# A change to a kernel

A Trainium2 kernel in raw Bass. Each change is traced through the code before it is run; then its result is given, and at the end why.

## The inputs

From the reference program:

~~~python
kernel_name = 'mk_vit_tower_cls_d1_tok_img768_r4_4bf7af'
~~~

The reference program's inputs, by name, type and shape:

~~~text
x: float32 [4, 3, 64, 64]
cls_tok: float32 [1, 1, 192]
L0_tok_W0: float32 [64, 48]
L0_tok_b0: float32 [64]
L0_tok_W1: float32 [64, 192]
L0_tok_b1: float32 [64]
L0_tok_W2: float32 [64, 768]
L0_tok_b2: float32 [64]
L0_tok_Wf: float32 [192, 192]
L0_tok_bf: float32 [192]
L0_tok_idx0: int32 [4096]
L0_tok_idx1: int32 [1024]
L0_tok_idx2: int32 [256]
L0_attn_w_qkv: float32 [192, 576]
L0_attn_w_proj: float32 [192, 192]
L0_attn_b_proj: float32 [192]
L0_ffn_router_w: float32 [192, 8]
L0_ffn_router_b: float32 [8]
L0_ffn_w1: float32 [8, 192, 512]
L0_ffn_w2: float32 [8, 192, 512]
L0_ffn_w3: float32 [8, 512, 192]
~~~

## The kernel

This version passes the check below. Parts that the changes do not touch are left out, as marked.

~~~python
from contextlib import ExitStack
import concourse.bass as bass
from concourse import mybir
ALU = mybir.AluOpType
ACT = mybir.ActivationFunctionType
AX_X = mybir.AxisListType.X
F32 = mybir.dt.float32
BF16 = mybir.dt.bfloat16
I32 = mybir.dt.int32
U32 = mybir.dt.uint32
B = 4
GRID = 64
CH = 3
GP = 16
N = GRID * GRID // GP
S = N + 1
C = 192
KH = C // 2
EMB = 64
H = 8
D = C // H
HG = 4
G = H // HG
HP = 32
GH = HG * D
P = 128
HALVES = N // P
TILES = B * HALVES + 1
CLS = TILES - 1
E = 8
HID = 512
HC = HID // P
ROW = C + 4
REG = (B * S + P - 1) // P * P
SLOTS = (B * S + E * (P - 1)) // P
STEPS = 4
assert (SLOTS - 3) % STEPS == 0
PAD_ROW = E * REG
NO_ROW = 1 << 20
EPS = 1e-5
SCALE = float(D) ** -0.5
G1 = 2
G2 = 8
N1, N2 = N // 4, N // 16
V0, V1, V2 = CH, CH * 4, CH * 16
L0, L1, L2 = GP * V0, GP * V1, GP * V2
GATHERS = GP // G2 + GP // G1 + HALVES * GP
COL1 = GP // G2
COL0 = COL1 + GP // G1
K_ID = 0
K_I1 = K_ID + P
K_MQ = K_I1 + 2 * HALVES * P
K_M8 = K_MQ + HG
K_SEL = K_M8 + G * H
K_E = K_SEL + G * P
K_BASE = K_E + E
K_TRI = K_BASE + E
K_ONE = K_TRI + P
K_J = K_ONE + P
NJ = REG // P
K_LE = K_J + E * NJ
K_S = K_LE + E * E
K_S128 = K_S + SLOTS * E
K_END = K_S128 + SLOTS
def build(nc, pix0, pix1, pix2, idx, lw, wft, lb, bf, cls_tok, wqkv, wproj, bproj, rw, rb, w1, w2, w3,
          consts, interp2, out):
    with ExitStack() as ctx:
        def sb(name, shape, dt=F32):
            return ctx.enter_context(nc.sbuf_tensor(name, shape, dt))
        area = sb("area", [P, 2 * H * HALVES * S])
        def carve(at, *shape):
            n = 1
            for size in shape[1:]:
                n *= size
            names = " ".join("abcd"[:len(shape) - 1])
            sizes = dict(zip("abcd", shape[1:]))
            return area[0:shape[0], at:at + n].rearrange(f"p ({names}) -> p {names}", **sizes), at + n
        def sem(name):
            return ctx.enter_context(nc.semaphore(name))
        scratch = nc.dram_tensor("routed_rows", (PAD_ROW + P, ROW), F32, kind="Internal").ap()
        psum = ctx.enter_context(nc.psum_tensor("psum", [P, 8, 512], F32))
        bank = [psum[:, i, :] for i in range(8)]
        k = sb("k", [P, K_END])
        ident = k[:, K_ID:K_ID + P]
        idx_sb = sb("idx_sb", [P, GATHERS], I32)
        lw_sb, at = carve(0, EMB, L0 + L1 + L2)
        wft_sb, at = carve(at, EMB, 3, C)
# ... lines 88 to 138 left out
        rpt = sb("rpt", [P, 2, S])
        part = sb("part", [P, S])
        ot = sb("ot", [P, B, G, S])
        rpc = sb("rpc", [P, 2, G, 2])
        rows = sb("rows", [P, TILES, ROW])
        h1 = rows[:, :, 0:C]
        rows_i = rows[:, :, :].bitcast(I32)
        stat2 = sb("stat2", [P, 2, 6])
        vare = sb("vare", [P, TILES])
        xn2 = sb("xn2", [P, 2, C])
        xt2 = sb("xt2", [KH, 2, 2, P])
        logits = sb("logits", [P, 2, E])
        top = sb("top", [P, 2, E])
        topi = sb("topi", [P, 2, E], U32)
        ntop = sb("ntop", [P, 2])
        prob_e = sb("prob_e", [P, 2, E])
        prob_s = sb("prob_s", [P, 2])
        chosen = sb("chosen", [P, TILES, E], BF16)
        place = sb("place", [P, 2, E])
        place2 = sb("place2", [P, 2, E])
        pos = sb("pos", [P, TILES])
        pos_i = sb("pos_i", [P, TILES], I32)
        empty = sb("empty", [P, 1, ROW])
        slot_f = sb("slot_f", [1, 2, SLOTS])
        slot_g = sb("slot_g", [1, SLOTS])
        slot_i = sb("slot_i", [1, 2, SLOTS], I32)
        xs, at = carve(0, P, SLOTS * ROW)
        xs_i = xs[:, :].bitcast(I32)
        xn3, at = carve(at, P, C)
        xt3, at = carve(at, KH, 2, P)
        gate, at = carve(at, P, HID)
        hid, at = carve(at, P, HID)
        hid_t, at = carve(at, P, HC, P)
        o_bf = sb("o_bf", [P, C], BF16)
        y, at = carve(at, P, C)
        y_row = sb("y_row", [P, 1], U32)
        nt, at = carve(at, 1, E * NJ + 6 * E)
        upto, at = carve(at, 1, E * E + E)
        le, at = carve(at, 1, SLOTS * E)
        wle, at = carve(at, 1, SLOTS * E)
        idx_in, lw_in, wft_in, k_in, int2_in, small_in, wqkv_in, attn_w_in, rout_w_in = (
            sem(n) for n in ("idx_in", "lw_in", "wft_in", "k_in", "int2_in", "small_in", "wqkv_in", "attn_w_in",
                             "rout_w_in"))
        w_in = [sem(f"w{e}_in") for e in range(E)]
        px2_in, px1_in = sem("px2_in"), sem("px1_in")
        px0_in = [sem(f"px0_in{i}") for i in range(HALVES)]
        px2_by_image, px1_by_image, px0_by_image = sem("px2_by_image"), sem("px1_by_image"), sem("px0_by_image")
        prep = sem("prep")
        consts_bf, lb_ready = sem("consts_bf"), sem("lb_ready")
        cw_mm, cw_ev = sem("cw_mm"), sem("cw_ev")
        clsn, cls_t, cls_ev, vcls_mm, vcls_ev = (sem(n) for n in ("clsn", "cls_t", "cls_ev", "vcls_mm", "vcls_ev"))
# ... lines 190 to 205 left out
        lg_mm, lg_ready, ntop_ready, pexp_ready, prob_ready, chosen_ready, rank_mm, place_ready, pos_ready = (
            sem(n) for n in ("lg_mm", "lg_ready", "ntop_ready", "pexp_ready", "prob_ready", "chosen_ready", "rank_mm",
                             "place_ready", "pos_ready"))
        row_ids, empty_ready, empty_out, row_out, cnt_mm, slots_ready = (
            sem(n) for n in ("row_ids", "empty_ready", "empty_out", "row_out", "cnt_mm", "slots_ready"))
        xs_in, xn3_ready, xt3_t, xt3_ev, up_mm, gate_ready, hid_ready, hid_t_t, hid_t_ev, down_mm, obf_ready, y_ready = (
            sem(n) for n in ("xs_in", "xn3_ready", "xt3_t", "xt3_ev", "up_mm", "gate_ready", "hid_ready", "hid_t_t",
                             "hid_t_ev", "down_mm", "obf_ready", "y_ready"))
        y_out, dve_done, h1_ready = (sem(n) for n in ("y_out", "dve_done", "h1_ready"))
        block = ctx.enter_context(nc.Block())
        MISC = (6, 7)
        HEADS = B * H
        PLAN = []
        for b in range(B):
            prev, nxt = b > 0, b + 1 < B
            PLAN += [
                [("ct", b)] + [("rk", b - 2)] * (b > 1),
                [("f", G * b - 1)] * prev + [("q", G * (b + 1))] * nxt,
                [("k", G * (b + 1))] * nxt,
                [("pj", b - 1)] * prev,
                [("q", G * (b + 1) + 1)] * nxt,
                [("f", G * b)] + [("k", G * (b + 1) + 1)] * nxt,
                [("cs", b + 1)] * nxt + [("xr", b - 1)] * prev,
                [("lg", b - 1)] * prev,
            ]
        PLAN += [[("rk", B - 2)], [("f", G * B - 1)], [],
                 [(kind, b) for kind in ("pj", "xr", "lg", "rk") for b in (B - 1, B)] + [("cn", 0)]]
        TURN_LAG = 2
        VALUES_LAG = 6
        FIRST = [(kind, g) for g in range(G) for kind in ("q", "k")] + [("cs", 0)]
        SPARE = {task: bank[MISC[i % 2]] for i, task in enumerate(FIRST + sum(PLAN, []))}
        def after_slots(eng, signal, s, each=1):
            if not (isinstance(s, int) and s == 0):
                eng.wait_ge(signal, s * each)
        @block.sync
        def _(sp):
            sp.dma_start(idx_sb[:, :], idx).then_inc(idx_in, 16)
            sp.dma_start(lw_sb[:, :], lw).then_inc(lw_in, 16)
            sp.dma_start(wft_sb[:, :, :], wft).then_inc(wft_in, 16)
            sp.dma_start(tok_l[L0:P, :, :, :].rearrange("p b h n -> p (b h n)"), interp2).then_inc(int2_in, 16)
            sp.dma_start(wqkv_sb[:, :, :], wqkv.rearrange("(p t) n -> p t n", t=2)).then_inc(wqkv_in, 16)
            sp.dma_start(wproj_sb[:, :, :], wproj).then_inc(attn_w_in, 16)
            sp.dma_start(rw_sb[:, :, :], rw.rearrange("(p t) n -> p t n", t=2)).then_inc(rout_w_in, 16)
            sp.dma_start(rb_sb[:, :], rb.broadcast_to([P, E])).then_inc(rout_w_in, 16)
            sp.wait_ge(empty_ready, 1)
            sp.wait_ge(px0_in[1], 16 * GP)
            for e in range(E):
                sp.dma_start(scratch[e * REG:(e + 1) * REG, :].rearrange("(p t) c -> p t c", p=P),
                             empty[:, :, :].broadcast_to([P, REG // P, ROW])).then_inc(empty_out, 16)
            sp.dma_start(scratch[PAD_ROW:PAD_ROW + P, :], empty[:, 0, :]).then_inc(empty_out, 16)
            for e in range(E):
                for i, w in enumerate((w1, w2)):
                    at = (2 * e + i) * 2 * HID
                    sp.dma_start(w12_sb[:, at:at + 2 * HID],
                                 w[e].rearrange("(p t) n -> p (t n)", t=2)).then_inc(w_in[e], 16)
                sp.dma_start(w3_sb[:, e * HC * C:(e + 1) * HC * C],
                             w3[e].rearrange("(p t) n -> p (t n)", t=HC)).then_inc(w_in[e], 16)
            sp.wait_ge(slots_ready, 1)
            sp.wait_ge(row_out, 16 * TILES)
            def load_slot(s):
                first = sp.value_load(slot_i[0:1, 1, bass.ds(s, 1)], min_val=0, max_val=PAD_ROW)
                after_slots(sp, xs_in, s, 16)
                sp.dma_start(xs[:, bass.ds(s * ROW, ROW)], scratch[bass.ds(first, P), :]).then_inc(xs_in, 16)
            load_slot(0)
            with sp.Fori(1, SLOTS) as s:
                load_slot(s)
        def tiles(b):
            return (HALVES * b, HALVES, P) if b < B else (CLS, 1, B)
        @block.gpsimd
        def _(pool):
            def gather(dst, src, col, signal):
                pool.indirect_dma_start(
                    out=dst, out_offset=None, in_=src,
                    in_offset=bass.IndirectOffsetOnAxis(ap=idx_sb[:, col:col + 1].bitcast(U32), axis=0),
                ).then_inc(signal, 16)
            def inverse_deviation(dst, var, n, signal):
                pool.tensor_tensor(dst, var, half_neg[:, 0:n][0:dst.shape[0]], ALU.pow).then_inc(signal, 1)
            pool.wait_ge(idx_in, 16)
            for g in range(GP // G2):
                gather(px2[:, g, :], pix2, g, px2_in)
            for g in range(GP // G1):
                gather(px1[:, g, :], pix1, COL1 + g, px1_in)
            pool.wait_ge(prep, 2)
            pool.wait_ge(var1_ready, 1)
            inverse_deviation(rstd1[0:B, CLS:TILES], mv1[0:B, CLS, 1:2], 1, rstd1_ready)
            for g in range(GP):
                gather(px0[:, g, :], pix0, COL0 + g, px0_in[0])
            for g in range(GP):
                if g == 13:
                    pool.wait_ge(var1_ready, 2)
                    inverse_deviation(rstd1[:, 0:B], mv1[:, 0:B, 1], B, rstd1_ready)
                gather(px0[:, GP + g, :], pix0, COL0 + GP + g, px0_in[1])
            pool.iota(rows_i[:, 0:CLS, C + 3], [[S, B], [P, HALVES]], base=1,
                      channel_multiplier=1).then_inc(row_ids, 1)
            pool.iota(rows_i[0:B, CLS, C + 3:C + 4], [[0, 1]], base=0, channel_multiplier=S).then_inc(row_ids, 1)
            pool.wait_ge(var1_ready, 3)
            inverse_deviation(rstd1[:, B:2 * B], mv1[:, B:2 * B, 1], B, rstd1_ready)
            def scatter(t, n):
                pool.indirect_dma_start(
                    out=scratch, out_offset=bass.IndirectOffsetOnAxis(ap=pos_i[0:n, t:t + 1].bitcast(U32), axis=0),
                    in_=rows[0:n, t, :], in_offset=None).then_inc(row_out, 16)
            def row_deviations(b):
                pool.wait_ge(var2_ready, b + 1)
                t, n, m = tiles(b)
                inverse_deviation(rows[0:m, t:t + n, C + 1], vare[0:m, t:t + n], n, rstd2_ready)
            def send_rows(b):
                t, n, m = tiles(b)
                pool.wait_ge(pos_ready, b + 1)
                pool.wait_ge(rstd2_ready, b + 1)
                pool.wait_ge(row_ids, 2)
                if b == 0:
                    pool.wait_ge(empty_out, 16 * (E + 1))
                for i in range(n):
                    scatter(t + i, m)
            def spread_queries(n):
                b, g = divmod(n, G)
                pool.wait_ge(q_in, n + 1)
                if b >= 2:
                    pool.wait_ge(sc_mm, H * (b - 1))
                for h in range(HG):
                    pool.tensor_scalar(q_head[:, b % 2, g, h, :], q_sb[:, 0:N], k[0:GH, K_MQ + h:K_MQ + h + 1], None,
                                       ALU.mult).then_inc(q_ev, 1)
            work = {"q": spread_queries, "pj": row_deviations, "rk": send_rows}
            for kind, n in FIRST + sum(PLAN, []):
                if kind in work:
                    work[kind](n)
            for s in range(SLOTS):
                pool.wait_ge(y_ready, s + 1)
                pool.indirect_dma_start(out=out, out_offset=bass.IndirectOffsetOnAxis(ap=y_row[:, 0:1], axis=0),
                                        in_=y[:, :], in_offset=None, bounds_check=B * S - 1,
                                        oob_is_err=False).then_inc(y_out, 16)
            pool.wait_ge(y_out, 16 * SLOTS)
        def probs_in(eng, hh):
            eng.wait_ge(pt_dve, (hh + 2) // 2)
            if hh >= 1:
                eng.wait_ge(pt_act, (hh + 1) // 2)
        @block.tensor
        def _(pe):
            def mm(dst, lhs, rhs, first, last):
                return pe.matmul(dst, lhs, rhs, start=first, stop=last)
            pe.wait_ge(lw_in, 16)
            pe.wait_ge(wft_in, 16)
            rounds = [[(0, L0, 0)], [(L0 + (L1 // G1) * g, L1 // G1, 1) for g in range(G1)]]
            rounds += [[(L0 + L1 + (L2 // G2) * g, L2 // G2, 2) for g in (j, j + 1)] for j in range(0, G2, 2)]
            for r, work in enumerate(rounds):
                if r >= 2:
                    pe.wait_ge(cw_ev, r - 1)
                for i, (at, m, level) in enumerate(work):
                    last = mm(bank[MISC[r % 2]][0:m, i * C:(i + 1) * C], lw_sb[:, at:at + m], wft_sb[:, level, :],
                              True, True)
                last.then_inc(cw_mm, 1)
            pe.wait_ge(k_in, 16)
            pe.wait_ge(clsn, 1)
            for t in range(2):
                last = pe.transpose(bank[5][0:KH, t * B:(t + 1) * B], xn1c[:, t:C:2], ident[0:B, 0:B])
            last.then_inc(cls_t, 1)
            pe.wait_ge(cls_ev, 1)
# ... lines 363 to 433 left out
            def queries_or_keys(kind, n, dst):
                b, g = divmod(n, G)
                at = (0 if kind == "q" else C) + g * GH
                for t in range(2):
                    last = mm(dst[0:GH, 0:S], wqkv_sb[:, t, at:at + GH], xt1[:, t, b, :], t == 0, t == 1)
                last.then_inc(q_mm if kind == "q" else k_mm, 1)
            def class_scores(b, dst):
                pe.wait_ge(qc_ev, G * (b + 1))
                pe.wait_ge(k_ev, G * (b + 1))
                for g in range(G):
                    last = mm(dst[0:H, 0:S], q_cls[:, b % 2, g, :], k_sb[:, b % 2, g, :], g == 0, g == G - 1)
                last.then_inc(csc_mm, 1)
            def class_turn(b, dst):
                pe.wait_ge(crp_ready, b + 1)
                for i in range(HALVES):
                    pe.transpose(dst[:, i * H:(i + 1) * H], probs_c[:, i * P:(i + 1) * P], ident[0:H, 0:H])
                for g in range(G):
                    last = mm(dst[:, 32 + 2 * g:34 + 2 * g], k[0:H, K_SEL + g * P:K_SEL + (g + 1) * P], rp_c[:, :],
                              True, True)
                last.then_inc(cp_t, 1)
            def scores(hh):
                b, h = divmod(hh, H)
                pe.wait_ge(q_ev, hh + 1)
                if h % HG == 0:
                    pe.wait_ge(k_ev, hh // HG + 1)
                if hh >= 2:
                    pe.wait_ge(exp_ready, 2 * (hh - 1))
                for i in range(HALVES):
                    last = mm(bank[2 * (hh % 2) + i][:, 0:S], q_head[:, b % 2, h // HG, h % HG, i * P:(i + 1) * P],
                              k_sb[:, b % 2, h // HG, :], True, True)
                last.then_inc(sc_mm, 1)
            def turn_probs(hh):
                h = hh % H
                pe.wait_ge(exp_ready, 2 * (hh + 1))
                if hh:
                    probs_in(pe, hh - 1)
                for i in range(HALVES):
                    for j in range(HALVES):
                        last = pe.transpose(bank[5][:, (j * HALVES + i) * P:(j * HALVES + i + 1) * P],
                                            probs[:, h, i, j * P:(j + 1) * P], ident)
                last.then_inc(p_t, 1)
# ... lines 475 to 487 left out
            def factors(n, dst):
                pe.wait_ge(rp_rows_ready, n + 1)
                for w in range(2):
                    for i in range(HALVES):
                        at = (w * HALVES + i) * P
                        last = pe.transpose(dst[:, at:at + P], rp_rows[:, w, i, :], ident)
                last.then_inc(rp_t, 1)
            def project(b, dst):
                if b < B:
                    pe.wait_ge(ot_ready, G * (b + 1))
                n = HALVES if b < B else 1
                for i in range(n):
                    for g in range(G):
                        lhs, m = (ot[:, b, g, i * P:(i + 1) * P], P) if b < B else (ot[:, :, g, N], B)
                        last = mm(dst[0:m, i * C:(i + 1) * C], lhs, wproj_sb[:, g, :], g == 0, g == G - 1)
                last.then_inc(proj_mm, 1)
            def turn_rows(b, dst):
                _, n, m = tiles(b)
                pe.wait_ge(xn2_ready, b + 1)
                for i in range(n):
                    for t in range(2):
                        last = pe.transpose(dst[0:KH, (i * 2 + t) * P:(i * 2 + t) * P + m], xn2[0:m, i, t:C:2],
                                            ident[0:m, 0:m])
                last.then_inc(xt2_t, 1)
            def route(b, dst):
                _, n, m = tiles(b)
                pe.wait_ge(xt2_ev, b + 1)
                for i in range(n):
                    for t in range(2):
                        last = mm(dst[0:m, i * E:(i + 1) * E], xt2[:, i, t, 0:m], rw_sb[:, t, :], t == 0, t == 1)
                last.then_inc(lg_mm, 1)
            def rank(b, dst):
                t0, n, m = tiles(b)
                pe.wait_ge(chosen_ready, b + 1)
                for i in range(n):
                    for before in range(t0 + i):
                        mm(dst[0:m, i * E:(i + 1) * E], one_bf[:, 0:m], chosen[:, before, :], before == 0, False)
                    last = mm(dst[0:m, i * E:(i + 1) * E], tri_bf[0:m, 0:m], chosen[0:m, t0 + i, :], t0 + i == 0, True)
                last.then_inc(rank_mm, 1)
            def count(_, dst):
                for t in range(TILES):
                    m = P if t < CLS else B
                    last = mm(dst[0:1, 0:E], one_bf[0:m, 0:1], chosen[0:m, t, :], t == 0, t == TILES - 1)
                last.then_inc(cnt_mm, 1)
            work = {
                "q": (lambda n, dst: queries_or_keys("q", n, dst), q_in), "k": (lambda n, dst: queries_or_keys("k", n, dst), k_ev),
                "cs": (class_scores, cexp_ready), "ct": (class_turn, cp_ev), "f": (factors, rp_ev),
                "pj": (project, h2_ready), "xr": (turn_rows, xt2_ev), "lg": (route, lg_ready), "rk": (rank, place_ready),
                "cn": (count, slots_ready),
            }
            last_turns = []
            def spare(kind, n):
                if len(last_turns) >= 2:
                    before, m = last_turns[-2]
                    pe.wait_ge(work[before][1], m + 1)
                last_turns.append((kind, n))
                work[kind][0](n, SPARE[kind, n])
            pe.wait_ge(rout_w_in, 16 * 2)
            pe.wait_ge(attn_w_in, 16 * 2)
            pe.wait_ge(consts_bf, 2)
            pe.wait_ge(v_ev, 2 * B)
            for task in FIRST:
                spare(*task)
            for hh in range(len(PLAN)):
                if hh < HEADS:
                    scores(hh)
                if TURN_LAG <= hh < HEADS + TURN_LAG:
                    turn_probs(hh - TURN_LAG)
                if hh >= VALUES_LAG and (hh - VALUES_LAG) % HG == 0:
                    values((hh - VALUES_LAG) // HG)
                for task in PLAN[hh]:
                    spare(*task)
            def slot_turn(s):
                pe.wait_ge(xn3_ready, s + 1)
                for t in range(2):
                    last = pe.transpose(bank[2][0:KH, t * P:(t + 1) * P], xn3[:, t:C:2], ident)
                last.then_inc(xt3_t, 1)
            def slot_up(s):
                e = pe.value_load(slot_i[0:1, 0, bass.ds(s, 1)], min_val=0, max_val=E - 1)
                pe.wait_ge(xt3_ev, s + 1)
                for i in range(2):
                    for t in range(2):
                        last = mm(bank[i][:, :], xt3[:, t, :],
                                  w12_sb[:, bass.ds(e * (4 * HID) + (i * 2 + t) * HID, HID)], t == 0, t == 1)
                last.then_inc(up_mm, 1)
            def slot_down(s):
                e = pe.value_load(slot_i[0:1, 0, bass.ds(s, 1)], min_val=0, max_val=E - 1)
                pe.wait_ge(hid_t_ev, s + 1)
                after_slots(pe, obf_ready, s)
                for c in range(HC):
                    last = mm(bank[4][:, 0:C], hid_t[:, c, :], w3_sb[:, bass.ds(e * (HC * C) + c * C, C)],
                              c == 0, c == HC - 1)
                last.then_inc(down_mm, 1)
            def slot_turn_hidden(s):
                pe.wait_ge(hid_ready, s + 1)
                for c in range(HC):
                    last = pe.transpose(bank[3][:, c * P:(c + 1) * P], hid[:, c:HID:HC], ident)
                last.then_inc(hid_t_t, 1)
            pe.wait_ge(slots_ready, 1)
            for e in range(E):
                pe.wait_ge(w_in[e], 16 * 3)
            slot_turn(0)
            slot_up(0)
            slot_turn(1)
            slot_turn_hidden(0)
            def slot_step(s):
                slot_up(s)
                slot_turn(s + 1)
                slot_down(s - 1)
                slot_turn_hidden(s)
            slot_step(1)
            with pe.Fori(0, (SLOTS - 3) // STEPS) as turn:
                for step in range(STEPS):
                    slot_step(turn * STEPS + 2 + step)
            slot_up(SLOTS - 1)
            slot_down(SLOTS - 2)
            slot_turn_hidden(SLOTS - 1)
            slot_down(SLOTS - 1)
        @block.scalar
        def _(act):
            act.dma_start(k[:, :], consts).then_inc(k_in, 16)
            act.dma_start(cls_x[:, :], cls_tok.broadcast_to([B, C])).then_inc(small_in, 16)
            act.dma_start(bf_sb[:, :], bf).then_inc(small_in, 16)
            act.dma_start(lb_sb[:, :], lb).then_inc(small_in, 16)
            act.dma_start(bproj_sb[:, :], bproj.broadcast_to([P, C])).then_inc(attn_w_in, 16)
            def copy(dst, src):
                return act.activation(dst, src, ACT.Copy)
            act.wait_ge(prep, 1)
            act.wait_ge(cw_mm, 1)
            copy(tok_r[0:L0, :], bank[MISC[0]][0:L0, 0:C]).then_inc(cw_ev, 1)
            act.wait_ge(cw_mm, 2)
            copy(c1[:, :, :], bank[MISC[1]][0:L1 // G1, 0:2 * C].rearrange("p (g c) -> p g c", g=2)).then_inc(cw_ev, 1)
            for j in range(G2 // 2):
                act.wait_ge(cw_mm, 3 + j)
                copy(c2[:, 2 * j:2 * j + 2, :],
                     bank[MISC[j % 2]][0:L2 // G2, 0:2 * C].rearrange("p (g c) -> p g c", g=2)).then_inc(cw_ev, 1)
            act.wait_ge(f2_mm, 1)
            copy(tok_r[EMB:P, :], bank[4][EMB:P, 0:C]).then_inc(f2_ev, 1)
            act.wait_ge(f1_mm, 1)
            copy(f1[:, :, :], bank[4][:, 0:2 * C].rearrange("p (g c) -> p g c", g=2)).then_inc(f1_ev, 1)
            act.wait_ge(prep, 5)
            def rows_turned(half, b):
                act.wait_ge(xt1_t, half * B + b + 1)
                copy(xt1[:, :, b, half * P:(half + 1) * P],
                     bank[MISC[b % 2]][0:KH, 0:2 * P].rearrange("p (t n) -> p t n", t=2)).then_inc(xt1_ev, 1)
            def values_made(half, b):
                act.wait_ge(v_mm, half * B + b + 1)
                copy(v_sb[:, b, half, :, 0:D],
                     bank[4 + b % 2][:, 0:C].rearrange("p (h d) -> p h d", h=H)).then_inc(v_ev, 1)
# ... lines 637 to 642 left out
            def queries(n, src):
                act.wait_ge(q_mm, n + 1)
                if n:
                    act.wait_ge(q_ev, HG * n)
                    act.wait_ge(qc_ev, n)
                act.activation(q_sb[:, :], src[0:GH, 0:S], ACT.Copy, scale=SCALE).then_inc(q_in, 1)
            def exps(hh):
                h = hh % H
                act.wait_ge(max_ready, hh + 1)
                if hh >= H:
                    act.wait_ge(p_t, hh - H + 1)
                    act.wait_ge(rp_ready, hh // HG - 1)
                for i in range(HALVES):
                    act.activation(probs[:, h, i, :], bank[2 * (hh % 2) + i][:, 0:S], ACT.Exp,
                                   bias=nmax[:, h, i:i + 1], accum_out=den[:, h, i:i + 1]).then_inc(exp_ready, 1)
            def turned_probs(hh):
                h = hh % H
                act.wait_ge(p_t, hh + 1)
                if hh >= H:
                    act.wait_ge(pv_mm, hh // HG - G + 1)
                copy(pt[:, h, :, 0:N], bank[5][:, :].rearrange("p (j n) -> p j n", j=2)).then_inc(pt_act, 1)
            def class_exps(b, src):
                act.wait_ge(cmax_ready, b + 1)
                if b:
                    act.wait_ge(cp_t, b)
                act.activation(probs_c[:, :], src[0:H, 0:S], ACT.Exp, bias=nmax_c[:, :],
                               accum_out=den_c[:, :]).then_inc(cexp_ready, 1)
            def factors(n, src):
                act.wait_ge(rp_t, n + 1)
                if n:
                    act.wait_ge(ot_ready, n)
                copy(rpt[:, :, 0:N], src[:, :].rearrange("p (w n) -> p w n", w=2)).then_inc(rp_ev, 1)
            def turned_rows(b, src):
                _, n, m = tiles(b)
                act.wait_ge(xt2_t, b + 1)
                if b:
                    act.wait_ge(lg_mm, b)
                src = src[0:KH, :].rearrange("p (i t n) -> p i t n", i=2, t=2)
                copy(xt2[:, 0:n, :, 0:m], src[:, 0:n, :, 0:m]).then_inc(xt2_ev, 1)
            def route_exps(b, _):
                _, n, m = tiles(b)
                act.wait_ge(ntop_ready, b + 1)
                if b:
                    act.wait_ge(prob_ready, b)
                for i in range(n):
                    act.activation(prob_e[0:m, i, :], logits[0:m, i, :], ACT.Exp, bias=ntop[0:m, i:i + 1],
                                   accum_out=prob_s[0:m, i:i + 1]).then_inc(pexp_ready, 1)
            work = {"q": queries, "cs": class_exps, "f": factors, "xr": turned_rows, "rk": route_exps}
            def tasks(plan):
                for kind, n in plan:
                    if kind in work:
                        work[kind](n, SPARE[kind, n])
            act.wait_ge(k_in, 16)
            tasks(FIRST)
            for hh in range(len(PLAN)):
                if hh < HEADS:
                    exps(hh)
                if TURN_LAG <= hh < HEADS + TURN_LAG and hh % 2 == 1:
                    turned_probs(hh - TURN_LAG)
                tasks(PLAN[hh])
            def slot_turned(s):
                act.wait_ge(xt3_t, s + 1)
                copy(xt3[:, :, :], bank[2][0:KH, 0:2 * P].rearrange("p (t n) -> p t n", t=2)).then_inc(xt3_ev, 1)
            def slot_gate(s):
                act.wait_ge(up_mm, s + 1)
                act.activation(gate[:, :], bank[0][:, :], ACT.Silu).then_inc(gate_ready, 1)
            def slot_result(s):
                act.wait_ge(down_mm, s + 1)
                after_slots(act, y_ready, s)
                copy(o_bf[:, :], bank[4][:, 0:C]).then_inc(obf_ready, 1)
            def slot_turned_hidden(s):
                act.wait_ge(hid_t_t, s + 1)
                copy(hid_t[:, :, :], bank[3][:, :].rearrange("p (c n) -> p c n", c=HC)).then_inc(hid_t_ev, 1)
            slot_turned(0)
            slot_gate(0)
            slot_turned(1)
            slot_turned_hidden(0)
            def slot_step(s):
                slot_gate(s)
                slot_turned(s + 1)
                slot_result(s - 1)
                slot_turned_hidden(s)
            slot_step(1)
            with act.Fori(0, (SLOTS - 3) // STEPS) as turn:
                for step in range(STEPS):
                    slot_step(turn * STEPS + 2 + step)
            slot_gate(SLOTS - 1)
            slot_result(SLOTS - 2)
            slot_turned_hidden(SLOTS - 1)
            slot_result(SLOTS - 1)
        @block.vector
        def _(dve):
            done = [0]
            def then(ins):
                done[0] += 1
                ins.then_inc(dve_done, 1)
                dve.wait_ge(dve_done, done[0])
            dve.memset(tok_r[:, :], 0.0).then_inc(prep, 1)
            dve.memset(half_neg[:, :], -0.5).then_inc(prep, 1)
            then(dve.memset(empty[:, :, :], 0.0))
            dve.memset(empty[:, :, C + 3:C + 4].bitcast(I32), NO_ROW).then_inc(empty_ready, 1)
            then(dve.memset(wv_pad[:, :, :, :], 0.0))
            dve.wait_ge(wqkv_in, 16)
            dve.memset(nmax[:, :, :], 0.0).then_inc(prep, 1)
            dve.tensor_copy(wv_pad[:, :, :, 0:D],
                            wqkv_sb[:, :, 2 * C:3 * C].rearrange("p t (h d) -> p t h d", h=H)).then_inc(prep, 1)
            dve.memset(v_sb[:, :, :, :, :], 0.0).then_inc(prep, 1)
            dve.wait_ge(k_in, 16)
            dve.tensor_copy(tri_bf[:, :], k[:, K_TRI:K_TRI + P]).then_inc(consts_bf, 1)
            dve.tensor_copy(one_bf[:, :], k[:, K_ONE:K_ONE + P]).then_inc(consts_bf, 1)
            dve.wait_ge(small_in, 16 * 3)
            dve.tensor_copy(lb_rep[:, :, :], lb_sb[:, :].unsqueeze(2).broadcast_to([EMB, 3, B * N2])).then_inc(lb_ready, 1)
            dve.wait_ge(attn_w_in, 16 * 2)
            def residual(tile, t, m, src):
                dve.tensor_tensor(h1[0:m, tile, :], src, bproj_sb[0:m, :], ALU.add).then_inc(h1_ready, 1)
                then(dve.bn_stats(stat1[0:m, t, :], src))
                then(dve.bn_aggr(mv1[0:m, t, :], stat1[0:m, t, :]))
            def plus_eps(t, n, m):
                dve.tensor_scalar(mv1[0:m, t:t + n, 1], mv1[0:m, t:t + n, 1], EPS, None, ALU.add).then_inc(var1_ready, 1)
            def by_image(dst, src, signal):
                dve.tensor_copy(dst.rearrange("p b (g v) -> p g b v", g=src.shape[1]),
                                src.rearrange("p g (b v) -> p g b v", b=B)).then_inc(signal, 1)
            def turned(dst, groups, rows_n, wait, signal):
                dve.wait_ge(wait, 1)
                dve.tensor_copy(dst.rearrange("p g b m -> p b g m"),
                                bank[5][0:rows_n, :].rearrange("p (b g m) -> p b g m", b=B, g=groups)).then_inc(signal, 1)
# ... lines 769 to 802 left out
            def class_query(n, _):
                b, g = divmod(n, G)
                dve.wait_ge(q_in, n + 1)
                if b >= 2:
                    dve.wait_ge(csc_mm, b - 1)
                dve.tensor_scalar(q_cls[:, b % 2, g, :], k[0:GH, K_M8 + g * H:K_M8 + (g + 1) * H], q_sb[:, N:S],
                                  None, ALU.mult).then_inc(qc_ev, 1)
            def keys(n, src):
                b, g = divmod(n, G)
                dve.wait_ge(k_mm, n + 1)
                if b >= 2:
                    dve.wait_ge(sc_mm, H * (b - 1))
                    dve.wait_ge(csc_mm, b - 1)
                dve.tensor_copy(k_sb[:, b % 2, g, :], src[0:GH, 0:S]).then_inc(k_ev, 1)
            def class_max(b, src):
                dve.wait_ge(csc_mm, b + 1)
                if b:
                    dve.wait_ge(cexp_ready, b)
                dve.tensor_reduce(nmax_c[:, :], src[0:H, 0:S], AX_X, ALU.max, negate=True).then_inc(cmax_ready, 1)
            def class_factors(b):
                dve.wait_ge(cexp_ready, b + 1)
                if b:
                    dve.wait_ge(cp_t, b)
                then(dve.reciprocal(rp_c[:, 0:1], den_c[:, :]))
                dve.tensor_scalar(rp_c[:, 1:2], probs_c[:, N:S], rp_c[:, 0:1], None, ALU.mult).then_inc(crp_ready, 1)
            def class_turned(b, src):
                dve.wait_ge(cp_t, b + 1)
                dve.tensor_copy(rpc[:, b % 2, :, :],
                                src[:, 32:32 + 2 * G].rearrange("p (g w) -> p g w", g=G)).then_inc(rpc_ready, 1)
                if b:
                    dve.wait_ge(col_ready, b)
                dve.tensor_copy(col[:, :, :], src[:, 0:HALVES * H].rearrange("p (j h) -> p j h", j=HALVES))\
                   .then_inc(cp_ev, 1)
            def class_columns(b):
                dve.wait_ge(cp_ev, b + 1)
                if b:
                    dve.wait_ge(pv_mm, G * b)
                dve.tensor_copy(pt[:, :, :, N].rearrange("p h j -> p j h"), col[:, :, :]).then_inc(col_ready, 1)
            def maxes(hh):
                h = hh % H
                dve.wait_ge(sc_mm, hh + 1)
                if hh >= H:
                    dve.wait_ge(exp_ready, 2 * (hh - H + 1))
                at = 2 * (hh % 2)
                dve.tensor_reduce(nmax[:, h, :], psum[:, at:at + HALVES, 0:S], AX_X, ALU.max, negate=True)\
                   .then_inc(max_ready, 1)
            def turned_probs(hh):
                h = hh % H
                dve.wait_ge(p_t, hh + 1)
                if hh >= H:
                    dve.wait_ge(pv_mm, hh // HG - G + 1)
                dve.tensor_copy(pt[:, h, :, 0:N], bank[5][:, :].rearrange("p (j n) -> p j n", j=2)).then_inc(pt_dve, 1)
# ... lines 855 to 879 left out
            def second_residual(b, src):
# ... lines 881 to 885 left out
                for i in range(n):
                    then(dve.bn_stats(stat2[0:m, i, :], rows[0:m, t + i, 0:C]))
                    then(dve.bn_aggr(rows[0:m, t + i, C:C + 2], stat2[0:m, i, :]))
                dve.tensor_scalar(vare[0:m, t:t + n], rows[0:m, t:t + n, C + 1], EPS, None, ALU.add)\
                   .then_inc(var2_ready, 1)
            def second_norm(b):
                t, n, m = tiles(b)
                dve.wait_ge(rstd2_ready, b + 1)
                if b:
                    dve.wait_ge(xt2_t, b)
                for i in range(n):
                    last = dve.tensor_scalar(xn2[0:m, i, :], rows[0:m, t + i, 0:C], rows[0:m, t + i, C:C + 1],
                                             rows[0:m, t + i, C + 1:C + 2], ALU.subtract, ALU.mult)
                last.then_inc(xn2_ready, 1)
            def choose(b, src):
# ... lines 901 to 909 left out
                then(last)
                dve.tensor_scalar(ntop[0:m, 0:n], top[0:m, 0:n, 0], -1.0, None, ALU.mult).then_inc(ntop_ready, 1)
                for i in range(n):
                    last = dve.max_index(topi[0:m, i, :], top[0:m, i, :], logits[0:m, i, :])
                then(last)
                for i in range(n):
                    last = dve.tensor_scalar(chosen[0:m, t + i, :], k[0:m, K_E:K_E + E], topi[0:m, i, 0:1], None,
                                             ALU.is_equal)
                last.then_inc(chosen_ready, 1)
# ... lines 919 to 927 left out
                dve.wait_ge(pexp_ready, min(HALVES * (b + 1), TILES))
                dve.reciprocal(rows[0:m, t:t + n, C + 2], prob_s[0:m, 0:n]).then_inc(prob_ready, 1)
                dve.tensor_copy(pos_i[0:m, t:t + n], pos[0:m, t:t + n]).then_inc(pos_ready, 1)
            def fill_slots(_, src):
                dve.wait_ge(cnt_mm, 1)
                one = k[0:1, :]
                def grid(at, a, c):
                    return one[:, at:at + a * c].rearrange("p (a c) -> p a c", a=a)
                over = nt[:, 0:E * NJ].rearrange("p (a c) -> p a c", a=E)
                n_slots, step, end = (nt[:, E * NJ + i * E:E * NJ + (i + 1) * E] for i in range(3))
                then(dve.tensor_tensor(over, src[0:1, 0:E].unsqueeze(2).broadcast_to([1, E, NJ]), grid(K_J, E, NJ),
                                       ALU.is_gt))
                then(dve.tensor_reduce(n_slots, over, AX_X, ALU.add))
                sums = upto[:, 0:E * E].rearrange("p (a c) -> p a c", a=E)
                then(dve.tensor_tensor(sums, n_slots.unsqueeze(1).broadcast_to([1, E, E]), grid(K_LE, E, E), ALU.mult))
                then(dve.tensor_reduce(end, sums, AX_X, ALU.add))
                le_g = le[:, :].rearrange("p (a c) -> p a c", a=SLOTS)
                then(dve.tensor_tensor(le_g, end.unsqueeze(1).broadcast_to([1, SLOTS, E]), grid(K_S, SLOTS, E),
                                       ALU.is_le))
                then(dve.tensor_reduce(slot_f[:, 0, :], le_g, AX_X, ALU.add))
                then(dve.tensor_scalar(step, n_slots, -float(P), float(REG), ALU.mult, ALU.add))
                wle_g = wle[:, :].rearrange("p (a c) -> p a c", a=SLOTS)
                then(dve.tensor_tensor(wle_g, le_g, step.unsqueeze(1).broadcast_to([1, SLOTS, E]), ALU.mult))
                then(dve.tensor_reduce(slot_f[:, 1, :], wle_g, AX_X, ALU.add))
                then(dve.tensor_tensor(slot_g[:, :], slot_f[:, 1, :], one[:, K_S128:K_S128 + SLOTS], ALU.add))
                dve.tensor_scalar(slot_i[:, 0, :], slot_f[:, 0, :], float(E - 1), None, ALU.min)
                dve.tensor_scalar(slot_i[:, 1, :], slot_g[:, :], float(PAD_ROW), None, ALU.min).then_inc(slots_ready, 1)
            work = {"q": class_query, "k": keys, "cs": class_max, "ct": class_turned,
                    "pj": second_residual, "lg": choose, "rk": place_rows, "cn": fill_slots}
            dve.wait_ge(rout_w_in, 16 * 2)
            for kind, n in FIRST:
                work[kind](n, SPARE[kind, n])
            class_factors(0)
            for hh in range(len(PLAN)):
                if hh < HEADS:
                    maxes(hh)
                if hh < HEADS - 1 and hh % H == 7:
                    class_factors(hh // H + 1)
                if TURN_LAG <= hh < HEADS + TURN_LAG and hh % 2 == 0:
                    turned_probs(hh - TURN_LAG)
                if HG <= hh <= HEADS and hh % HG == 0:
                    ratios(hh // HG - 1)
                if hh >= VALUES_LAG and (hh - VALUES_LAG) % HG == 0:
                    finish_group((hh - VALUES_LAG) // HG)
                if hh < HEADS and hh % H == 3:
                    class_columns(hh // H)
                if H < hh < HEADS and hh % H == 5:
                    second_norm(hh // H - 1)
                for kind, n in PLAN[hh]:
                    if kind == "xr" and hh > HEADS:
                        second_norm(n)
                    if kind in work:
                        work[kind](n, SPARE[kind, n])
            def slot_norm(s):
                dve.wait_ge(xs_in, (s + 1) * 16)
                after_slots(dve, xt3_t, s)
                dve.tensor_scalar(xn3[:, :], xs[:, bass.ds(s * ROW, C)], xs[:, bass.ds(s * ROW + C, 1)],
                                  xs[:, bass.ds(s * ROW + C + 1, 1)], ALU.subtract, ALU.mult).then_inc(xn3_ready, 1)
            def slot_hidden(s):
                dve.wait_ge(gate_ready, s + 1)
                after_slots(dve, hid_t_t, s)
                dve.tensor_tensor(hid[:, :], gate[:, :], bank[1][:, :], ALU.mult).then_inc(hid_ready, 1)
            def slot_rows(s):
                dve.wait_ge(obf_ready, s + 1)
                after_slots(dve, y_out, s, 16)
                dve.tensor_copy(y_row[:, :], xs_i[:, bass.ds(s * ROW + C + 3, 1)])
                dve.scalar_tensor_tensor(out=y[:, :], in0=o_bf[:, :], scalar=xs[:, bass.ds(s * ROW + C + 2, 1)],
                                         in1=xs[:, bass.ds(s * ROW, C)], op0=ALU.mult, op1=ALU.add)\
                   .then_inc(y_ready, 1)
            slot_norm(0)
            slot_norm(1)
            slot_hidden(0)
            def slot_step(s):
                slot_norm(s + 1)
                slot_hidden(s)
                slot_rows(s - 1)
            slot_step(1)
            with dve.Fori(0, (SLOTS - 3) // STEPS) as turn:
                for step in range(STEPS):
                    slot_step(turn * STEPS + 2 + step)
            slot_hidden(SLOTS - 1)
            slot_rows(SLOTS - 2)
            slot_rows(SLOTS - 1)
def shape_constants():
    import numpy as np
    k = np.zeros((P, K_END), np.float32)
    p = np.arange(P)
    k[:, K_ID:K_ID + P] = np.eye(P)
    def interpolation(m):
        at = np.clip((np.arange(N) + 0.5) * (m / N) - 0.5, 0.0, m - 1)
        lo = np.floor(at).astype(int)
        w = np.zeros((m, N), np.float32)
        np.add.at(w, (lo, np.arange(N)), 1.0 - (at - lo))
        np.add.at(w, (np.minimum(lo + 1, m - 1), np.arange(N)), at - lo)
        return w
    w1, w2 = interpolation(N1), interpolation(N2)
    for odd in range(2):
        k[odd * N1:(odd + 1) * N1, K_I1 + odd * N:K_I1 + (odd + 1) * N] = w1
    for h in range(HG):
        k[h * D:(h + 1) * D, K_MQ + h] = 1.0
        for g in range(G):
            k[h * D:(h + 1) * D, K_M8 + g * H + g * HG + h] = 1.0
    for g in range(G):
        for h in range(HG):
            k[g * HG + h, K_SEL + g * P + h * HP:K_SEL + g * P + (h + 1) * HP] = 1.0
    k[:, K_E:K_E + E] = np.arange(E)
    k[:, K_BASE:K_BASE + E] = np.arange(E) * REG
    k[:, K_TRI:K_TRI + P] = p[:, None] < p[None, :]
    k[:, K_ONE:K_ONE + P] = 1.0
    k[0, K_J:K_J + E * NJ] = np.tile(np.arange(NJ) * P, E)
    k[0, K_LE:K_LE + E * E] = (np.arange(E)[None, :] <= np.arange(E)[:, None]).ravel()
    k[0, K_S:K_S + SLOTS * E] = np.repeat(np.arange(SLOTS), E)
    k[0, K_S128:K_S128 + SLOTS] = np.arange(SLOTS) * P
    two = np.zeros((P - L0, B, N), np.float32)
    for b in range(B):
        two[EMB - L0 + b * N2:EMB - L0 + (b + 1) * N2, b] = w2
    return k, two.reshape(P - L0, B * N)
def kernel(x, cls_tok, L0_tok_W0, L0_tok_b0, L0_tok_W1, L0_tok_b1, L0_tok_W2, L0_tok_b2, L0_tok_Wf, L0_tok_bf,
           L0_tok_idx0, L0_tok_idx1, L0_tok_idx2, L0_attn_w_qkv, L0_attn_w_proj, L0_attn_b_proj, L0_ffn_router_w,
           L0_ffn_router_b, L0_ffn_w1, L0_ffn_w2, L0_ffn_w3):
    import concourse.bacc as bacc
    import numpy as np
    from concourse.bass_utils import run_bass_kernel_spmd
    x = np.asarray(x)
    def patches(p):
        n = GRID // p
        t = x.reshape(B, CH, n, p, n, p).transpose(2, 4, 0, 3, 5, 1)
        return t.reshape(n * n, B * p * p * CH)
    idx0, idx1, idx2 = (np.asarray(a) for a in (L0_tok_idx0, L0_tok_idx1, L0_tok_idx2))
    idx = np.concatenate([
# ... lines 1058 to 1077 left out
    args = [nc.dram_tensor(name, a.shape, mybir.dt.from_np(a.dtype), kind="ExternalInput").ap()
            for name, a in arrays.items()]
    out = nc.dram_tensor("out", (B * S, C), F32, kind="ExternalOutput").ap()
    build(nc, *args, out)
    got = run_bass_kernel_spmd(nc, [arrays], core_ids=[0]).results[0]["out"]
    return got.reshape(B, S, C)
~~~

## The check

Each version is built for the chip and then run in the instruction-level simulator with its race detector on. The run must end, and the outputs must be finite and agree with the reference within bounds. A version can fail by a data race, a semaphore race, a deadlock, NaN or inf, wrong values, a read of memory that it has not written, or a refusal by the build. The simulator fills memory that was never written with NaN and refuses most reads of bytes that still belong to an earlier tile.

## Change 1, to the kernel above

~~~diff
--- before.py
+++ after.py
@@ -33,8 +33,9 @@
 ROW = C + 4
 REG = (B * S + P - 1) // P * P
 SLOTS = (B * S + E * (P - 1)) // P
-STEPS = 4
-assert (SLOTS - 3) % STEPS == 0
+MIN_SLOTS = (B * S + P - 1) // P
+STEPS = 3
+assert (MIN_SLOTS - 3) % STEPS == 0
 PAD_ROW = E * REG
 NO_ROW = 1 << 20
 EPS = 1e-5
@@ -161,7 +162,7 @@
         empty = sb("empty", [P, 1, ROW])
         slot_f = sb("slot_f", [1, 2, SLOTS])
         slot_g = sb("slot_g", [1, SLOTS])
-        slot_i = sb("slot_i", [1, 2, SLOTS], I32)
+        slot_i = sb("slot_i", [1, 3, SLOTS], I32)
         xs, at = carve(0, P, SLOTS * ROW)
         xs_i = xs[:, :].bitcast(I32)
         xn3, at = carve(at, P, C)
@@ -237,6 +238,17 @@
         def after_slots(eng, signal, s, each=1):
             if not (isinstance(s, int) and s == 0):
                 eng.wait_ge(signal, s * each)
+        def used_slots(eng):
+            eng.wait_ge(slots_ready, 1)
+            return eng.value_load(slot_i[0:1, 2, 0:1], min_val=MIN_SLOTS, max_val=SLOTS)
+        def while_used(eng, used, s, step, finish, state=None):
+            if s == SLOTS:
+                finish(s - 1, state)
+                return
+            with eng.If(used == s):
+                finish(s - 1, state)
+            with eng.If(used > s):
+                while_used(eng, used, s + 1, step, finish, step(s, state))
         @block.sync
         def _(sp):
             sp.dma_start(idx_sb[:, :], idx).then_inc(idx_in, 16)
@@ -269,6 +281,7 @@
             load_slot(0)
             with sp.Fori(1, SLOTS) as s:
                 load_slot(s)
+            sp.wait_ge(xs_in, 16 * SLOTS)
         def tiles(b):
             return (HALVES * b, HALVES, P) if b < B else (CLS, 1, B)
         @block.gpsimd
@@ -329,12 +342,15 @@
             for kind, n in FIRST + sum(PLAN, []):
                 if kind in work:
                     work[kind](n)
-            for s in range(SLOTS):
+            def slot_out(s, _=None):
                 pool.wait_ge(y_ready, s + 1)
                 pool.indirect_dma_start(out=out, out_offset=bass.IndirectOffsetOnAxis(ap=y_row[:, 0:1], axis=0),
                                         in_=y[:, :], in_offset=None, bounds_check=B * S - 1,
                                         oob_is_err=False).then_inc(y_out, 16)
-            pool.wait_ge(y_out, 16 * SLOTS)
+            used = used_slots(pool)
+            for s in range(MIN_SLOTS):
+                slot_out(s)
+            while_used(pool, used, MIN_SLOTS, slot_out, lambda s, _: pool.wait_ge(y_out, 16 * (s + 1)))
         def probs_in(eng, hh):
             eng.wait_ge(pt_dve, (hh + 2) // 2)
             if hh >= 1:
@@ -562,16 +578,16 @@
                 for t in range(2):
                     last = pe.transpose(bank[2][0:KH, t * P:(t + 1) * P], xn3[:, t:C:2], ident)
                 last.then_inc(xt3_t, 1)
-            def slot_up(s):
-                e = pe.value_load(slot_i[0:1, 0, bass.ds(s, 1)], min_val=0, max_val=E - 1)
+            def expert_of(s):
+                return pe.value_load(slot_i[0:1, 0, bass.ds(s, 1)], min_val=0, max_val=E - 1)
+            def slot_up(s, e):
                 pe.wait_ge(xt3_ev, s + 1)
                 for i in range(2):
                     for t in range(2):
                         last = mm(bank[i][:, :], xt3[:, t, :],
                                   w12_sb[:, bass.ds(e * (4 * HID) + (i * 2 + t) * HID, HID)], t == 0, t == 1)
                 last.then_inc(up_mm, 1)
-            def slot_down(s):
-                e = pe.value_load(slot_i[0:1, 0, bass.ds(s, 1)], min_val=0, max_val=E - 1)
+            def slot_down(s, e):
                 pe.wait_ge(hid_t_ev, s + 1)
                 after_slots(pe, obf_ready, s)
                 for c in range(HC):
@@ -583,26 +599,31 @@
                 for c in range(HC):
                     last = pe.transpose(bank[3][:, c * P:(c + 1) * P], hid[:, c:HID:HC], ident)
                 last.then_inc(hid_t_t, 1)
-            pe.wait_ge(slots_ready, 1)
+            used = used_slots(pe)
             for e in range(E):
                 pe.wait_ge(w_in[e], 16 * 3)
+            def slot_step(s, experts):
+                before, e = experts
+                slot_up(s, e)
+                if not isinstance(s, int) or s + 1 < SLOTS:
+                    slot_turn(s + 1)
+                slot_down(s - 1, before)
+                following = e, (expert_of(s + 1) if not isinstance(s, int) or s + 1 < SLOTS else e)
+                slot_turn_hidden(s)
+                return following
             slot_turn(0)
-            slot_up(0)
+            experts = expert_of(0), expert_of(1)
+            slot_up(0, experts[0])
             slot_turn(1)
             slot_turn_hidden(0)
-            def slot_step(s):
-                slot_up(s)
-                slot_turn(s + 1)
-                slot_down(s - 1)
-                slot_turn_hidden(s)
-            slot_step(1)
-            with pe.Fori(0, (SLOTS - 3) // STEPS) as turn:
+            experts = slot_step(1, experts)
+            slot_step(2, experts)
+            with pe.Fori(0, (MIN_SLOTS - 3) // STEPS) as turn:
+                experts = expert_of(turn * STEPS + 2), expert_of(turn * STEPS + 3)
                 for step in range(STEPS):
-                    slot_step(turn * STEPS + 2 + step)
-            slot_up(SLOTS - 1)
-            slot_down(SLOTS - 2)
-            slot_turn_hidden(SLOTS - 1)
-            slot_down(SLOTS - 1)
+                    experts = slot_step(turn * STEPS + 3 + step, experts)
+            experts = expert_of(MIN_SLOTS - 1), expert_of(MIN_SLOTS)
+            while_used(pe, used, MIN_SLOTS, slot_step, lambda s, experts: slot_down(s, experts[0]), experts)
         @block.scalar
         def _(act):
             act.dma_start(k[:, :], consts).then_inc(k_in, 16)
@@ -713,23 +734,23 @@
             def slot_turned_hidden(s):
                 act.wait_ge(hid_t_t, s + 1)
                 copy(hid_t[:, :, :], bank[3][:, :].rearrange("p (c n) -> p c n", c=HC)).then_inc(hid_t_ev, 1)
+            used = used_slots(act)
             slot_turned(0)
             slot_gate(0)
             slot_turned(1)
             slot_turned_hidden(0)
-            def slot_step(s):
+            def slot_step(s, _=None):
                 slot_gate(s)
-                slot_turned(s + 1)
+                if not isinstance(s, int) or s + 1 < SLOTS:
+                    slot_turned(s + 1)
                 slot_result(s - 1)
                 slot_turned_hidden(s)
             slot_step(1)
-            with act.Fori(0, (SLOTS - 3) // STEPS) as turn:
+            slot_step(2)
+            with act.Fori(0, (MIN_SLOTS - 3) // STEPS) as turn:
                 for step in range(STEPS):
-                    slot_step(turn * STEPS + 2 + step)
-            slot_gate(SLOTS - 1)
-            slot_result(SLOTS - 2)
-            slot_turned_hidden(SLOTS - 1)
-            slot_result(SLOTS - 1)
+                    slot_step(turn * STEPS + 3 + step)
+            while_used(act, used, MIN_SLOTS, slot_step, lambda s, _: slot_result(s))
         @block.vector
         def _(dve):
             done = [0]
@@ -950,6 +971,7 @@
                 then(dve.tensor_tensor(wle_g, le_g, step.unsqueeze(1).broadcast_to([1, SLOTS, E]), ALU.mult))
                 then(dve.tensor_reduce(slot_f[:, 1, :], wle_g, AX_X, ALU.add))
                 then(dve.tensor_tensor(slot_g[:, :], slot_f[:, 1, :], one[:, K_S128:K_S128 + SLOTS], ALU.add))
+                dve.tensor_copy(slot_i[:, 2, 0:1], end[:, E - 1:E])
                 dve.tensor_scalar(slot_i[:, 0, :], slot_f[:, 0, :], float(E - 1), None, ALU.min)
                 dve.tensor_scalar(slot_i[:, 1, :], slot_g[:, :], float(PAD_ROW), None, ALU.min).then_inc(slots_ready, 1)
             work = {"q": class_query, "k": keys, "cs": class_max, "ct": class_turned,
@@ -994,20 +1016,21 @@
                 dve.scalar_tensor_tensor(out=y[:, :], in0=o_bf[:, :], scalar=xs[:, bass.ds(s * ROW + C + 2, 1)],
                                          in1=xs[:, bass.ds(s * ROW, C)], op0=ALU.mult, op1=ALU.add)\
                    .then_inc(y_ready, 1)
+            used = used_slots(dve)
             slot_norm(0)
             slot_norm(1)
             slot_hidden(0)
-            def slot_step(s):
-                slot_norm(s + 1)
+            def slot_step(s, _=None):
+                if not isinstance(s, int) or s + 1 < SLOTS:
+                    slot_norm(s + 1)
                 slot_hidden(s)
                 slot_rows(s - 1)
             slot_step(1)
-            with dve.Fori(0, (SLOTS - 3) // STEPS) as turn:
+            slot_step(2)
+            with dve.Fori(0, (MIN_SLOTS - 3) // STEPS) as turn:
                 for step in range(STEPS):
-                    slot_step(turn * STEPS + 2 + step)
-            slot_hidden(SLOTS - 1)
-            slot_rows(SLOTS - 2)
-            slot_rows(SLOTS - 1)
+                    slot_step(turn * STEPS + 3 + step)
+            while_used(dve, used, MIN_SLOTS, slot_step, lambda s, _: slot_rows(s))
 def shape_constants():
     import numpy as np
     k = np.zeros((P, K_END), np.float32)
~~~

### Trace

1. The diff, hunk by hunk.
 - Constants: `MIN_SLOTS` is added, `STEPS` goes from 4 to 3, and the assert is on `MIN_SLOTS`.
 - `slot_i` grows from `[1, 2, SLOTS]` to `[1, 3, SLOTS]`.
 - `used_slots` (wait on `slots_ready`, load `slot_i[0,2,0]`) and the recursive `while_used` are new.
 - sync: a final `wait_ge(xs_in, 16 * SLOTS)`.
 - gpsimd: `slot_out` runs 9 times, then the nest; the final wait on `y_out` moves into `finish`.
 - tensor: expert numbers are carried as a pair; step 2 is peeled; the loop covers fewer slots; the tail becomes the nest.
 - scalar and vector: the same reshaping, with `slot_turned(s + 1)` and `slot_norm(s + 1)` guarded at the end.
 - `fill_slots`: one added `tensor_copy` from `end[:, E - 1:E]` into `slot_i[:, 2, 0:1]`.

2. Constants. B*S = 4*257 = 1028. REG = 1152, NJ = 9, SLOTS = (1028 + 1016)//128 = 15, MIN_SLOTS = 1155//128 = 9. The assert gives (9-3) % 3 = 0, and each loop runs 2 trips. `PAD_ROW` = 9216.

3. Can the used count leave 9..15? `chosen` is compared with `topi[0:m, i, 0:1]`, one expert per row, and `count` sums eight tiles of 128 rows and one of 4, so the counts total 1028. `n_slots` counts j with 128*j < count, which is ceil(count/128). The sum is at least ceil(1028/128) = 9 and at most 15. `end` is the running sum under `K_LE`, so its entry 7 is the total. The bounds `min_val=MIN_SLOTS, max_val=SLOTS` hold.

4. Is the new copy legal and ordered? Both operands are [1, 1] in SBUF on VectorE, fp32 to int32, with a small whole number that is exact. `end` was finished by `then(dve.tensor_reduce(end, sums, AX_X, ALU.add))`, which waits on `dve_done`. The copy carries no increment; `slots_ready` is raised by the last `tensor_scalar`, two instructions later. The Trainium skill's ScalarE/VectorE queues are strict FIFO, and the next operation starts only once the pipe has emptied. None of the three reads another's output. `slot_i[:, 0, :]` already has the same form and is read by PE. Every reader of element [2,0] first does `eng.wait_ge(slots_ready, 1)`, vector itself included. Only that element of row 2 is read, so the 14 unwritten ones do not matter. Growth is 60 bytes on the partition.

5. Could the earlier wait for `slots_ready` close a cycle? `cn` is last in `PLAN`. On gpsimd `used_slots` follows all `send_rows` and `row_deviations`; on scalar it follows `tasks(PLAN[hh])`, so `route_exps` for every b has been issued. On tensor it follows `count`; on vector it follows `fill_slots`. Nothing that `fill_slots` needs lies after any of these waits.

6. Tensor by hand. `expert_of(0), expert_of(1)`; up(0), turn(1), turn_hidden(0). Step 1 with (e0, e1): up(1,e1), turn(2), down(0,e0), returns (e1,e2). Step 2: up(2,e2), turn(3), down(1,e1); its pair is discarded. Loop trip 0 loads slots 2 and 3, then steps 3, 4, 5. Trip 1 loads turn*3+2 = 5 and 6, then steps 6, 7, 8; the last does turn(9) and `expert_of(9)`, an index below 15. After it, `expert_of(8), expert_of(9)`. The expert pairing is right at each entry.

7. The nest with used = 9. `used == 9` gives down(8,e8). Vector has done norm(9), hidden(8), rows(7), and then `slot_rows(8)`; scalar has done turned(9), result(7), turned_hidden(8), and then `slot_result(8)`. gpsimd has sent 0..8 and waits `y_out` 144. Counts: turn(9) needs `xn3_ready` 10, given by norm(9), which needs `xs_in` 160, given by sync, which still loads all 15. turned(9) needs `xt3_t` 10, given. down(8) needs `hid_t_ev` 9 and `obf_ready` 8, both given. rows(8) needs `obf_ready` 9 and `y_out` 128, given. No engine waits on a tenth `y_ready`.

8. Used = 12, a middle value. `step(s, state)` is an argument evaluated inside `with eng.If(used > s)`, so steps 9, 10, 11 are emitted inside their own guards, and `used == 12` yields finish(11). The pair after step 11 is (e11, e12), and finish takes `experts[0]` = e11. Used = 15: step 14 skips turn(15), norm(15) and turned(15) on all three engines; the Python branch `s == SLOTS` gives finish(14), with pair (e14, e14). The three guards agree, so no count is short.

9. Does norm of slot `used` touch unread or unwritten bytes? For used = 9, slot 9 has slot_f[1] = 9216 - 128*9, plus 1152, which is 9216, so `first` = PAD_ROW. Those 128 rows come from `empty`, zeros in the first columns; xn3 is 0*0. The results never leave xt3. Later slots likewise load PAD rows, and nothing reads them.

10. Are rows dropped from `out`? Real rows sit only in slots below the total; the others carried `NO_ROW`, which `bounds_check` discarded. Skipping them leaves `out` unchanged.

11. Which waits went away? The old final wait `y_out, 16 * SLOTS` becomes 16*(s+1) in the branch taken, equal to the scatters issued. Vector used to wait on every `xs_in`; now up to five loads have no such wait, and `sp.wait_ge(xs_in, 16 * SLOTS)` covers them. Within a load chain each slot waits for the previous full increment, so no two loads share the semaphore in flight.

12. Buffer reuse at the tail. up(s) overwrites banks 0 and 1 after turn_hidden(s-1), which waited `hid_ready` s, itself after gate(s-1). turn(s+1) into bank 2 follows up(s)'s wait `xt3_ev` s+1. turn_hidden(s) into bank 3 follows down(s-1), which waited `hid_t_ev` s. Bank 4 is held by `obf_ready`. `y` and `y_row` are held by `y_out`. The order inside a step is unchanged, so peeling step 2 alters none of this.

13. Could the value carried across branches be wrong? `experts` pairs are loaded in an enclosing block before the inner guards, so each load runs before its use. Products such as `e * (HC * C)` appear in both the `== s` branch and the `> s` branch. Whether the builder would reuse a register filled only in the skipped branch, and how many registers six nested levels hold on tensor, is not shown; the Trainium skill does not say. The same holds for `used == s` as a runtime comparison. Those remain residual risks, not findings.

14. Left-out code: `choose`, `place_rows`, `second_residual`, `values`, `ratios`, `finish_group` and part of `kernel` are not altered by the diff.

15. Weighing. No data, semaphore or value fault follows from the printed lines. The riskiest new access is the load of `slot_i[0:1, 2, 0:1]` on five engines, closed by `eng.wait_ge(slots_ready, 1)` after the in-order vector writes. The remaining doubt is the builder's handling of nested conditions and registers. The forecast is that the version passes.

Verdict before the run: it passes the check (chance of passing: 80 in 100).

### Result

The version passed the check.

## Why change 1 passed

A near version failed with a semaphore race:

~~~text
SemaphoreRace: The program ends on core 0 but no engine of the core is ordered after these semaphore increments. Wait for each on core 0 before the program ends (a plain Pool drain also waits for Pool's own DMAs):
  semaphore $201 xs_in: SP (I-144) (incremented it to 240)
~~~

From that version to this one:

~~~diff
--- before.py
+++ after.py
@@ -282,4 +282,5 @@
             with sp.Fori(1, SLOTS) as s:
                 load_slot(s)
+            sp.wait_ge(xs_in, 16 * SLOTS)
         def tiles(b):
             return (HALVES * b, HALVES, P) if b < B else (CLS, 1, B)
~~~

The easiest place to break was the end of the program. `load_slot` still issues all 15 loads, and each adds 16 to `xs_in`, so the last one brings it to 240. Before the change, vector ran `slot_norm` for every slot, and its wait `dve.wait_ge(xs_in, (s + 1) * 16)` reached 240. Now, for totals below 15, vector stops at `slot_norm(used)`, which waits for 16 * (used + 1). With 9 slots used that is 160, and five loads follow unobserved. Only a total of 14 or 15 still leads to a wait for 240.

Inside the loop each load waits for its predecessor through `after_slots(sp, xs_in, s, 16)`, but nothing follows the last load. The near version lacks only `sp.wait_ge(xs_in, 16 * SLOTS)`. Its message names exactly that increment: `xs_in`, from SP, "incremented it to 240", with no engine ordered after it at the program's end. The added wait is for 16 * 15 = 240 and closes it.

The rule comes from the message: some engine must be ordered after the last load's increment before the program ends. It does not show that every compute increment needs a wait: for totals below 15 nothing waits for the `xt3_ev` increment of `slot_turned(used)`, and the version passed. The message also implies that the tested inputs used at most 13 slots. The skipped tail leaves no wait short of its increments on the other engines, because tensor, scalar, vector and gpsimd branch on one value read after `slots_ready`.

On a chip. No chip run of this version is shown, and a pass in the simulator leaves that open.

The trace in hindsight. Step 11 decided it: it lists the waits that went away, counts up to five uncovered loads, and names `sp.wait_ge(xs_in, 16 * SLOTS)` as what covers them, which the near version's message confirms. Its list is not complete: tensor's wait for the last `xt3_ev` increment also goes away for totals below 15, without a report. Step 4 overstates the pipe: the Trainium skill's VectorE page says that a next instruction that is not held starts before the pipe has emptied, so the step's case rests on queue order and on the three writes being independent. Step 15 is false in "on five engines": `used_slots` is called by gpsimd, tensor, scalar and vector, which is four; sync only waits on `slots_ready`. Step 15 also ranks that load as the riskiest access and does not return to the final `xs_in` wait. Step 10 leans on `place_rows`, which is left out, for which slots hold real rows. Step 13's doubts about registers and nested conditions are settled for the build and for the branch that the inputs took; totals of 14 and 15 were not run.

To carry over. When consumers are made to stop early at a runtime count while a producer still issues every DMA, check that some engine waits for the producer's final semaphore value before the program ends.
